# Prologue rescheduling: tile-0 adjacency work split into groups, small loads moved to the Pool queue, fused score-column reduction

A Trainium2 kernel in raw Bass, reviewed for correctness before it was run.

## The reference

~~~python
import numpy as np
import jax
import jax.numpy as jnp
def _softmax(x, axis=-1):
    return jax.nn.softmax(x, axis=axis)
def _gelu(x):
    return jax.nn.gelu(x, approximate=True)
def _silu(x):
    return jax.nn.silu(x)
def _sigmoid(x):
    return jax.nn.sigmoid(x)
def _layernorm(x, axis=-1, eps=1e-05):
    m = jnp.mean(x, axis=axis, keepdims=True)
    v = jnp.var(x, axis=axis, keepdims=True)
    return (x - m) / jnp.sqrt(v + eps)
def _scatter_add(tgt, idx, src, axis=0):
    return tgt.at[idx].add(src)
def _segment_sum(src, seg, n):
    return jax.ops.segment_sum(src, seg, n)
kernel_name = 'mk_adj_resnorm_d1_adj_r2_a66e38'
def setup_inputs(seed: int=0):
    np.random.seed(seed)
    _w = jnp.asarray
    def _rec_inputs():
        import jax
        import jax.numpy as jnp
        _gk = jax.random.key(seed)
        x = -0.0005963 + 1.001 * jax.random.normal(jax.random.fold_in(_gk, 1), (2048, 256), jnp.float32)
        _w = (1.0 + jnp.arange(2048, dtype=jnp.float32)) ** (-0.5)
        _w = _w / _w.mean()
        _pij = jnp.clip(0.0078125 * _w[:, None] * _w[None, :], 0.0, 1.0)
        _a = jax.random.uniform(jax.random.fold_in(_gk, 2), (2048, 2048)) < _pij
        _af = _a.astype(jnp.float32)
        adj = _af
        return (x, adj)
    x, adj = _rec_inputs()
    def _L0_gnn_setup():
        import jax, jax.numpy as jnp
        import numpy as np
        N = 3072
        D_IN = 256
        D_OUT = 256
        DENSITY = 0.005
        key = jax.random.key(seed)
        ks = jax.random.split(key, 12)
        x = jax.random.normal(ks[0], (N, D_IN), dtype=jnp.float32)
        adj_a = (jax.random.uniform(ks[1], (N, N)) < DENSITY).astype(jnp.float32)
        adj_b = (jax.random.uniform(ks[2], (N, N)) < DENSITY).astype(jnp.float32)
        W_sa = jax.random.normal(ks[3], (D_IN, D_OUT), dtype=jnp.float32) * (1.414 / np.sqrt(D_IN + D_OUT))
        a_sa = jax.random.normal(ks[4], (1, 2 * D_OUT), dtype=jnp.float32) * (1.414 / np.sqrt(1 + 2 * D_OUT))
        stdv = 1.0 / np.sqrt(D_OUT)
        W_gcnb = jax.random.uniform(ks[5], (D_IN, D_OUT), minval=-stdv, maxval=stdv, dtype=jnp.float32)
        b_gcnb = jax.random.uniform(ks[6], (D_OUT,), minval=-stdv, maxval=stdv, dtype=jnp.float32)
        s = 1.0 / np.sqrt(2 * D_IN)
        Wa = jax.random.uniform(ks[7], (1, 2 * D_IN), minval=-s, maxval=s, dtype=jnp.float32)
        ba = jax.random.uniform(ks[8], (1,), minval=-s, maxval=s, dtype=jnp.float32)
        Wb = jax.random.uniform(ks[9], (1, 2 * D_IN), minval=-s, maxval=s, dtype=jnp.float32)
        bb = jax.random.uniform(ks[10], (1,), minval=-s, maxval=s, dtype=jnp.float32)
        return {'x': x, 'adj_a': adj_a, 'adj_b': adj_b, 'W_sa': W_sa, 'a_sa': a_sa, 'W_gcnb': W_gcnb, 'b_gcnb': b_gcnb, 'Wa': Wa, 'ba': ba, 'Wb': Wb, 'bb': bb}
    _L0_gnn_all = _L0_gnn_setup()
    _L0_gnn_in = {k: v for k, v in _L0_gnn_all.items() if k in ('W_sa', 'a_sa', 'W_gcnb', 'b_gcnb', 'Wa', 'ba', 'Wb', 'bb')}
    del _L0_gnn_all
    return {'x': x, 'adj': adj, 'L0_gnn_W_sa': _L0_gnn_in['W_sa'], 'L0_gnn_a_sa': _L0_gnn_in['a_sa'], 'L0_gnn_W_gcnb': _L0_gnn_in['W_gcnb'], 'L0_gnn_b_gcnb': _L0_gnn_in['b_gcnb'], 'L0_gnn_Wa': _L0_gnn_in['Wa'], 'L0_gnn_ba': _L0_gnn_in['ba'], 'L0_gnn_Wb': _L0_gnn_in['Wb'], 'L0_gnn_bb': _L0_gnn_in['bb']}
def reference(x, adj, L0_gnn_W_sa, L0_gnn_a_sa, L0_gnn_W_gcnb, L0_gnn_b_gcnb, L0_gnn_Wa, L0_gnn_ba, L0_gnn_Wb, L0_gnn_bb):
    import jax
    import jax.numpy as jnp
    def _L0_gnn_ref(x, adj_a, adj_b, W_sa, a_sa, W_gcnb, b_gcnb, Wa, ba, Wb, bb):
        import jax, jax.numpy as jnp
        import numpy as np
        N = 3072
        D_IN = 256
        D_OUT = 256
        DENSITY = 0.005
        type_sum_a = adj_a @ x
        type_sum_b = adj_b @ x
        attn_a = jax.nn.sigmoid(jnp.concatenate([type_sum_a, x], axis=1) @ Wa.T + ba)
        attn_b = jax.nn.sigmoid(jnp.concatenate([type_sum_b, x], axis=1) @ Wb.T + bb)
        h = x @ W_sa
        Hd = h.shape[1]
        s_left = h @ a_sa[0, :Hd]
        s_right = h @ a_sa[0, Hd:]
        scores = s_left[:, None] + s_right[None, :]
        e = jnp.where(adj_a != 0, jnp.exp(-jax.nn.leaky_relu(scores, 0.01)), 0.0)
        attn = e / (jnp.sum(e, axis=1, keepdims=True) + 1e-05)
        x_a = attn @ h
        x_b = adj_b @ (x @ W_gcnb) + b_gcnb
        return jax.nn.sigmoid(attn_a * x_a + attn_b * x_b)
    x = _layernorm(x + _L0_gnn_ref(x, adj, adj, L0_gnn_W_sa, L0_gnn_a_sa, L0_gnn_W_gcnb, L0_gnn_b_gcnb, L0_gnn_Wa, L0_gnn_ba, L0_gnn_Wb, L0_gnn_bb), axis=-1)
    return x
_drawn_inputs = setup_inputs
def setup_inputs(seed=0):
    import zlib
    import numpy as np
    out = dict(_drawn_inputs(seed))
    spreads = {}
    factors = {'L0_gnn_a_sa': 3.375, 'L0_gnn_b_gcnb': 8.0, 'L0_gnn_Wa': 3.152}
    for name, (base, spread) in spreads.items():
        noise = np.random.default_rng([zlib.crc32(name.encode()), seed]).standard_normal(out[name].shape)
        drawn = base * np.exp(spread * noise) if base else spread * noise
        out[name] = jnp.asarray(drawn.astype(out[name].dtype))
    for name, factor in factors.items():
        out[name] = (out[name] * factor).astype(out[name].dtype)
    return out
~~~

## The kernel before

This version passed the check below.

~~~python
import concourse.bass as bass
from concourse import mybir
from contextlib import ExitStack
def gated_two_relation_gnn_kernel(
    nc: bass.Bass,
    x: bass.AP,
    adj: bass.AP,
    W_sa: bass.AP,
    a_sa: bass.AP,
    W_g: bass.AP,
    b_g: bass.AP,
    Wa: bass.AP,
    ba: bass.AP,
    Wb: bass.AP,
    bb: bass.AP,
    out: bass.AP,
):
    fp32 = mybir.dt.float32
    f32r = mybir.dt.float32r
    u32 = mybir.dt.uint32
    ALU = mybir.AluOpType
    ACT = mybir.ActivationFunctionType
    AX = mybir.AxisListType
    P = 128
    N, D = x.shape
    NT = N // P
    NC = D // P
    S = 32
    B = P // S
    NG = 4
    G = NT // NG
    EW = D + 1
    MW = D + 2
    HW = D + 4
    SLOPE = 0.01
    EPS_DEN, EPS_LN = 1e-05, 1e-05
    x_v = x.rearrange("(b k s) d -> b s k d", b=B, s=S)
    adj_v = adj.rearrange("(b t s) (a n) -> b t a s n", b=B, s=S, a=B)
    out_v = out.rearrange("(b t s) d -> t b s d", b=B, s=S)
    ctx = ExitStack()
    with ctx:
        def sb(name, shape, dt=fp32):
            return ctx.enter_context(nc.sbuf_tensor(name, shape, dt))
        def pb(name):
            return ctx.enter_context(nc.psum_tensor(name, [P, 512], fp32))
        def sem(name):
            return ctx.enter_context(nc.semaphore(name))
        xs = sb("xs", [P, NT, D])
        wsa = sb("wsa", [P, NC, HW])
        wg = sb("wg", [P, NC, MW])
        gate_rows = sb("gate_rows", [4, D])
        a_bc = sb("a_bc", [P, 2, D])
        bg_bc = sb("bg_bc", [P, D])
        gate_bias = sb("gate_bias", [P, 2])
        adj_in = sb("adj_in", [P, 2, B, N // B])
        ident = sb("ident", [P, P])
        ones = sb("ones", [P, P])
        eps = sb("eps", [P, 1])
        minus_half = sb("minus_half", [P, 1])
        x_slot = sb("x_slot", [P, 2, D])
        xT = sb("xT", [P, 2, NC, P])
        hD = sb("hD", [P, NT, EW + 1])
        xw_hi = sb("xw_hi", [P, NT, MW], f32r)
        xw_lo = sb("xw_lo", [P, NT, MW], f32r)
        s_own = sb("s_own", [P, NT, 4])
        gate_own = sb("gate_own", [P, NT, 2])
        wprod = sb("wprod", [P, 2 * NC, D])
        sl_sq = sb("sl_sq", [P, 2, P])
        sl_bc = sb("sl_bc", [P, NT, P])
        adjT = sb("adjT", [P, 2, NT, P])
        maskT = sb("maskT", [P, 2, NT, P], f32r)
        sg = sb("sg", [P, NT, P])
        eT = sb("eT", [P, 2, NT, P])
        gz = sb("gz", [P, 2])
        gt = sb("gt", [P, 2])
        gate = sb("gate", [P, 2])
        den = sb("den", [P, 1])
        rden = sb("rden", [P, 1])
        coef = sb("coef", [P, 1])
        xb_bias = sb("xb_bias", [P, D])
        xb_gated = sb("xb_gated", [P, D])
        mix = sb("mix", [P, D])
        tmix = sb("tmix", [P, D])
        res = sb("res", [P, D])
        stats = sb("stats", [P, 6])
        mean_var = sb("mean_var", [P, 2])
        var_eps = sb("var_eps", [P, 1])
        rstd = sb("rstd", [P, 1])
        y = sb("y", [P, 2, D])
        pT = [pb("pT0"), pb("pT1")]
        pE = [pb("pE0"), pb("pE1")]
        pM = [pb("pM0"), pb("pM1")]
        pS = pb("pS")
        pU = pb("pU")
        x_in = [sem(f"x_in{g}") for g in range(NG)]
        rows_in = sem("rows_in")
        wsa_in = sem("wsa_in")
        wg_in = sem("wg_in")
        small_in = sem("small_in")
        adj_arrived = [sem("adj_arrived0"), sem("adj_arrived1")]
        zeros_set = sem("zeros_set")
        const = sem("const")
        wprod_done = sem("wprod_done")
        wcol_done = sem("wcol_done")
        x_slot_full = sem("x_slot_full")
        xT_made = sem("xT_made")
        xT_copied = sem("xT_copied")
        proj_m_done = sem("proj_m_done")
        proj_done = sem("proj_done")
        gate_cols_made = sem("gate_cols_made")
        gate_cols_copied = sem("gate_cols_copied")
        dc_done = sem("dc_done")
        gate_own_done = sem("gate_own_done")
        hi_done = sem("hi_done")
        s_own_done = sem("s_own_done")
        sq_done = sem("sq_done")
        pE_read = sem("pE_read")
        pM_read = sem("pM_read")
        slT_made = sem("slT_made")
        sl_bc_done = sem("sl_bc_done")
        adjT_done = sem("adjT_done")
        maskT_done = sem("maskT_done")
        sg_done = sem("sg_done")
        sg0_done = sem("sg0_done")
        eT0_done = sem("eT0_done")
        eT_done = sem("eT_done")
        nbr_done = sem("nbr_done")
        att_done = sem("att_done")
        gz_done = sem("gz_done")
        gt_done = sem("gt_done")
        gate_done = sem("gate_done")
        den_done = sem("den_done")
        rden_done = sem("rden_done")
        coef_done = sem("coef_done")
        xb_bias_done = sem("xb_bias_done")
        xb_gated_done = sem("xb_gated_done")
        mix_done = sem("mix_done")
        tmix_done = sem("tmix_done")
        res_done = sem("res_done")
        stats_done = sem("stats_done")
        var_done = sem("var_done")
        var_eps_done = sem("var_eps_done")
        rstd_done = sem("rstd_done")
        y_done = sem("y_done")
        y_out = [sem("y_out0"), sem("y_out1")]
        block = ctx.enter_context(nc.Block())
        def steps(eng, first, last, body):
            pairs = (last - first) // 2
            if pairs > 1:
                with eng.Fori(0, pairs) as r:
                    for t in (first, first + 1):
                        body(r * 2 + t, t % 2, r + t // 2)
            else:
                for t in range(first, first + 2 * pairs):
                    body(t, t % 2, t // 2)
            if (last - first) % 2:
                body(last - 1, (last - 1) % 2, (last - 1) // 2)
        def from_tile(t, n):
            return not isinstance(t, int) or t >= n
        @block.sync
        def _(sp):
            def load_x(g):
                for b in range(B):
                    sp.dma_start(xs[S * b:S * (b + 1), G * g:G * (g + 1), :],
                                 x_v[b, :, G * g:G * (g + 1), :]).then_inc(x_in[g], 16)
            def load(t, slot):
                for b in range(B):
                    sp.dma_start(adj_in[:, slot, b, :],
                                 adj_v[b, t]).then_inc(adj_arrived[slot], 16)
            def store(t, slot):
                sp.wait_ge(y_done, t + 1)
                sp.dma_start(out_v[t], y[:, slot, :]).then_inc(y_out[slot], 16)
            def load_ahead(t, slot, _):
                sp.wait_ge(adjT_done, t + 1)
                load(t + 2, slot)
                if from_tile(t, 2):
                    store(t - 2, slot)
            load_x(0)
            sp.dma_start(wg[:, :, 0:D], W_g.rearrange("(c p) n -> p c n", p=P)).then_inc(wg_in, 16)
            sp.wait_ge(x_in[0], 16 * B)
            for g in range(1, NG):
                load_x(g)
            load(0, 0)
            load(1, 1)
            load_ahead(0, 0, 0)
            load_ahead(1, 1, 0)
            steps(sp, 2, NT - 2, load_ahead)
            for t in range(NT - 4, NT):
                store(t, t % 2)
            for slot in range(2):
                sp.wait_ge(y_out[slot], 16 * (NT // 2))
        @block.gpsimd
        def _(pool):
            nc.gpsimd.memset(ident[:], 0.0).then_inc(zeros_set, 1)
            pool.wait_ge(zeros_set, 1)
            nc.gpsimd.affine_select(out=ident[:], in_=ident[:], compare_op=ALU.not_equal, fill=1.0,
                                    base=0, pattern=[[-1, P]], channel_multiplier=1).then_inc(const, 1)
            nc.gpsimd.memset(ones[:], 1.0).then_inc(const, 1)
            nc.gpsimd.memset(eps[:], EPS_LN).then_inc(const, 1)
            nc.gpsimd.memset(minus_half[:], -0.5).then_inc(const, 1)
            def fill_slot(k, slot):
                if from_tile(k, 4):
                    pool.wait_ge(xT_made, k - 1)
                nc.gpsimd.tensor_copy(x_slot[:, slot, :], xs[:, k, :]).then_inc(x_slot_full, 1)
            def repeat_sl(k, slot):
                pool.wait_ge(s_own_done, k + 1)
                if from_tile(k, 2):
                    pool.wait_ge(slT_made, k - 1)
                nc.gpsimd.tensor_tensor(sl_sq[:, slot, :], ones[:], s_own[:, k, 1:2].to_broadcast([P, P]),
                                        ALU.mult).then_inc(sq_done, 1)
            def fill_and_repeat(k, slot, _):
                fill_slot(k, slot)
                repeat_sl(k - 2, slot)
            pool.wait_ge(const, 4)
            pool.wait_ge(x_in[0], 16 * B)
            fill_slot(2, 0)
            fill_slot(3, 1)
            repeat_sl(0, 0)
            repeat_sl(1, 1)
            for g in range(1, NG):
                pool.wait_ge(x_in[g], 16 * B)
                steps(pool, G * g, G * (g + 1), fill_and_repeat)
            for k in (NT - 2, NT - 1):
                repeat_sl(k, k % 2)
            def inverse_deviation(t, *_):
                pool.wait_ge(var_done, t + 1)
                nc.gpsimd.tensor_tensor(var_eps[:], mean_var[:, 1:2], eps[:], ALU.add).then_inc(var_eps_done, 1)
                pool.wait_ge(var_eps_done, t + 1)
                nc.gpsimd.tensor_tensor(rstd[:], var_eps[:], minus_half[:], ALU.pow).then_inc(rstd_done, 1)
            steps(pool, 0, NT, inverse_deviation)
        @block.scalar
        def _(act):
            act.dma_start(wsa[:, :, 0:D], W_sa.rearrange("(c p) n -> p c n", p=P)).then_inc(wsa_in, 16)
            for n, w in enumerate((Wa, Wb)):
                act.dma_start(gate_rows[n:n + 3:2, :], w.rearrange("o (s n) -> (o s) n", s=2)).then_inc(rows_in, 16)
            act.dma_start(a_bc[:].rearrange("p s n -> p (s n)"), a_sa.to_broadcast([P, 2 * D])).then_inc(wsa_in, 16)
            act.dma_start(bg_bc[:], b_g.rearrange("(o n) -> o n", o=1).to_broadcast([P, D])).then_inc(small_in, 16)
            act.dma_start(gate_bias[:, 0:1], ba.rearrange("(o n) -> o n", o=1).to_broadcast([P, 1])).then_inc(small_in, 16)
            act.dma_start(gate_bias[:, 1:2], bb.rearrange("(o n) -> o n", o=1).to_broadcast([P, 1])).then_inc(small_in, 16)
            act.wait_ge(gate_cols_made, 1)
            cols = pU[:, 0:4 * NC].rearrange("p (c n) -> p c n", c=NC)
            nc.scalar.activation(wg[:, :, D:D + 2], cols[:, :, 0:2], ACT.Copy).then_inc(gate_cols_copied, 1)
            nc.scalar.activation(wsa[:, :, D + 2:D + 4], cols[:, :, 2:4], ACT.Copy).then_inc(gate_cols_copied, 1)
            def projected(k, slot):
                act.wait_ge(proj_m_done, k + 1)
                nc.scalar.activation(xw_hi[:, k, :], pM[slot][:, 0:MW], ACT.Copy).then_inc(hi_done, 1)
                act.wait_ge(proj_done, k + 1)
                nc.scalar.activation(hD[:, k, D:D + 2], pE[slot][:, D:D + 2], ACT.Exp,
                                     scale=SLOPE / (1.0 - SLOPE)).then_inc(dc_done, 1)
            def keep_sl(k):
                act.wait_ge(slT_made, k + 1)
                nc.scalar.activation(sl_bc[:, k, :], pS[:, 0:P], ACT.Copy).then_inc(sl_bc_done, 1)
            def exponentials_0(k):
                act.wait_ge(s_own_done, k + 1)
                nc.scalar.activation(sg[:, k, :], sl_bc[:, 0, :], ACT.Exp, bias=s_own[:, k, 0:1]).then_inc(sg0_done, 1)
            def projected_and_last(k, slot, _):
                projected(k, slot)
                keep_sl(k - 1)
                exponentials_0(k - 1)
            def round_mask(t, slot):
                act.wait_ge(adjT_done, t + 1)
                if from_tile(t, 2):
                    act.wait_ge(att_done, t - 1)
                nc.scalar.activation(maskT[:, slot].rearrange("p k i -> p (k i)"),
                                     adjT[:, slot].rearrange("p k i -> p (k i)"), ACT.Copy).then_inc(maskT_done, 1)
            def exponentials(t):
                if from_tile(t, 2):
                    act.wait_ge(eT_done, t - 1)
                else:
                    act.wait_ge(eT0_done, NG)
                for k in range(NT):
                    last = nc.scalar.activation(sg[:, k, :], sl_bc[:, t, :], ACT.Exp, bias=s_own[:, k, 0:1])
                last.then_inc(sg_done, 1)
            def gates(t):
                act.wait_ge(gz_done, t + 1)
                nc.scalar.activation(gt[:], gz[:], ACT.Tanh, scale=0.5).then_inc(gt_done, 1)
            def squash(t):
                act.wait_ge(mix_done, t + 1)
                nc.scalar.activation(tmix[:], mix[:], ACT.Tanh, scale=0.5).then_inc(tmix_done, 1)
            projected(0, 0)
            projected(1, 1)
            keep_sl(0)
            act.wait_ge(sl_bc_done, 1)
            exponentials_0(0)
            steps(act, 2, NT // 2, projected_and_last)
            round_mask(0, 0)
            steps(act, NT // 2, NT, projected_and_last)
            exponentials_0(NT - 1)
            round_mask(1, 1)
            keep_sl(NT - 1)
            act.wait_ge(sl_bc_done, NT)
            exponentials(1)
            def beside_sums(t, slot, _):
                round_mask(t + 1, 1 - slot)
                gates(t - 1)
                exponentials(t + 1)
                squash(t - 1)
            steps(act, 1, NT - 1, beside_sums)
            for t in (NT - 2, NT - 1):
                gates(t)
                squash(t)
        @block.vector
        def _(dve):
            def copy_xT(k, slot):
                dve.wait_ge(xT_made, k + 1)
                if from_tile(k, 2):
                    dve.wait_ge(proj_done, k - 1)
                nc.vector.tensor_copy(xT[:, slot].rearrange("p c i -> p (c i)"), pT[slot][:, 0:D]).then_inc(xT_copied, 1)
            def projected(k, slot):
                dve.wait_ge(hi_done, k + 1)
                nc.vector.tensor_tensor(xw_lo[:, k, :], pM[slot][:, 0:MW], xw_hi[:, k, :].bitcast(fp32),
                                        ALU.subtract).then_inc(pM_read, 1)
                dve.wait_ge(dc_done, k + 1)
                nc.vector.tensor_copy(s_own[:, k, :], pE[slot][:, D:HW]).then_inc(s_own_done, 1)
                nc.vector.tensor_scalar(hD[:, k, 0:D], pE[slot][:, 0:D], hD[:, k, D:D + 1], None,
                                        ALU.mult).then_inc(pE_read, 1)
            def copy_and_projected(k, slot, _):
                copy_xT(k + 1, 1 - slot)
                projected(k, slot)
            def transpose_adj(t, slot, half):
                dve.wait_ge(adj_arrived[slot], half * (16 * B) + 16 * B)
                if from_tile(t, 2):
                    dve.wait_ge(maskT_done, t - 1)
                nc.vector.transpose(adjT[:, slot].bitcast(u32).rearrange("p k (b s) -> p b k s", b=B),
                                    adj_in[:, slot].bitcast(u32).rearrange("p b (k r) -> p b k r", r=S)
                                    ).then_inc(adjT_done, 1)
            copy_xT(0, 0)
            dve.wait_ge(wsa_in, 32)
            n = 0
            for c in range(NC):
                for side, col in ((1, D), (0, D + 1)):
                    nc.vector.scalar_tensor_tensor(wprod[:, n, :], wsa[:, c, 0:D], SLOPE - 1.0, a_bc[:, side, :],
                                                   ALU.mult, ALU.mult).then_inc(wprod_done, 1)
                    n += 1
                    dve.wait_ge(wprod_done, n)
                    nc.vector.reduce_sum(wsa[:, c, col:col + 1], wprod[:, n - 1, :], axis=AX.X).then_inc(wcol_done, 1)
            copy_and_projected(0, 0, 0)
            copy_and_projected(1, 1, 0)
            steps(dve, 2, NT // 2 - 2, copy_and_projected)
            transpose_adj(0, 0, 0)
            steps(dve, NT // 2 - 2, NT - 1, copy_and_projected)
            transpose_adj(1, 1, 0)
            projected(NT - 1, 1)
            dve.wait_ge(maskT_done, 1)
            for g in range(NG):
                dve.wait_ge(sg0_done, G * (g + 1))
                part = slice(G * g, G * (g + 1))
                last = nc.vector.scalar_tensor_tensor(
                    eT[:, 0, part].rearrange("p k i -> p (k i)"), sg[:, part].rearrange("p k i -> p (k i)"), 1.0,
                    maskT[:, 0, part].bitcast(fp32).rearrange("p k i -> p (k i)"), ALU.min, ALU.mult)
                last.then_inc(eT0_done, 1)
            dve.wait_ge(small_in, 48)
            dve.wait_ge(s_own_done, NT)
            nc.vector.tensor_tensor(gate_own[:], s_own[:, :, 2:4],
                                    gate_bias[:].unsqueeze(1).to_broadcast([P, NT, 2]), ALU.add).then_inc(gate_own_done, 1)
            def weigh(t, slot):
                dve.wait_ge(sg_done, t)
                dve.wait_ge(maskT_done, t + 1)
                if from_tile(t, 2):
                    dve.wait_ge(att_done, t - 1)
                flat = "p k i -> p (k i)"
                nc.vector.scalar_tensor_tensor(eT[:, slot].rearrange(flat), sg[:].rearrange(flat), 1.0,
                                               maskT[:, slot].bitcast(fp32).rearrange(flat),
                                               ALU.min, ALU.mult).then_inc(eT_done, 1)
            def gate_logits(t, slot):
                dve.wait_ge(nbr_done, t + 1)
                nc.vector.tensor_tensor(gz[:], pM[slot][:, D:D + 2], gate_own[:, t, :], ALU.add).then_inc(gz_done, 1)
            def gated_neighbours(t, slot):
                dve.wait_ge(gt_done, t + 1)
                nc.vector.tensor_scalar(gate[:], gt[:], 0.5, 0.5, ALU.mult, ALU.add).then_inc(gate_done, 1)
                dve.wait_ge(gate_done, t + 1)
                nc.vector.tensor_scalar(xb_bias[:], bg_bc[:], gate[:, 1:2], None, ALU.mult).then_inc(xb_bias_done, 1)
                dve.wait_ge(xb_bias_done, t + 1)
                nc.vector.scalar_tensor_tensor(xb_gated[:], pM[slot][:, 0:D], gate[:, 1:2], xb_bias[:],
                                               ALU.mult, ALU.add).then_inc(xb_gated_done, 1)
            def mix_sums(t, slot):
                dve.wait_ge(att_done, t + 1)
                nc.vector.tensor_scalar(den[:], pE[slot][:, D:D + 1], hD[:, t, D + 1:D + 2], EPS_DEN,
                                        ALU.mult, ALU.add).then_inc(den_done, 1)
                dve.wait_ge(den_done, t + 1)
                nc.vector.reciprocal(rden[:], den[:]).then_inc(rden_done, 1)
                dve.wait_ge(rden_done, t + 1)
                nc.vector.tensor_scalar(coef[:], gate[:, 0:1], hD[:, t, D + 1:D + 2], rden[:, 0:1],
                                        ALU.mult, ALU.mult).then_inc(coef_done, 1)
                dve.wait_ge(coef_done, t + 1)
                nc.vector.scalar_tensor_tensor(mix[:], pE[slot][:, 0:D], coef[:, 0:1], xb_gated[:],
                                               ALU.mult, ALU.add).then_inc(mix_done, 1)
            def residual(t):
                dve.wait_ge(tmix_done, t + 1)
                nc.vector.scalar_tensor_tensor(res[:], tmix[:], 0.5, xs[:, t, :], ALU.mult, ALU.add).then_inc(res_done, 1)
                dve.wait_ge(res_done, t + 1)
                nc.vector.bn_stats(stats[:], res[:]).then_inc(stats_done, 1)
            def variance(t):
                nc.vector.bn_aggr(mean_var[:], stats[:]).then_inc(var_done, 1)
            def normalise(t, slot, half):
                dve.wait_ge(rstd_done, t + 1)
                if from_tile(t, 2):
                    dve.wait_ge(y_out[slot], half * 16)
                nc.vector.tensor_scalar(y[:, slot, :], res[:], mean_var[:, 0:1], rstd[:, 0:1],
                                        ALU.subtract, ALU.mult).then_inc(y_done, 1)
            transpose_adj(2, 0, 1)
            dve.wait_ge(gate_own_done, 1)
            weigh(1, 1)
            def beside_sums(t, slot, half):
                gate_logits(t - 1, 1 - slot)
                if from_tile(t, 2):
                    normalise(t - 2, slot, half - 1)
                gated_neighbours(t - 1, 1 - slot)
                mix_sums(t - 1, 1 - slot)
                if not isinstance(t, int) or t + 2 < NT:
                    transpose_adj(t + 2, slot, half + 1)
                residual(t - 1)
                dve.wait_ge(stats_done, t)
                weigh(t + 1, 1 - slot)
                variance(t - 1)
            for t in (1, 2, 3):
                beside_sums(t, t % 2, t // 2)
            steps(dve, 4, NT - 2, beside_sums)
            beside_sums(NT - 2, 0, NT // 2 - 1)
            normalise(NT - 3, 1, NT // 2 - 2)
            for t in (NT - 2, NT - 1):
                gate_logits(t, t % 2)
                gated_neighbours(t, t % 2)
                mix_sums(t, t % 2)
                residual(t)
                dve.wait_ge(stats_done, t + 1)
                variance(t)
                normalise(t, t % 2, t // 2)
        @block.tensor
        def _(pe):
            def transpose_x(k, slot):
                if from_tile(k, 2):
                    pe.wait_ge(x_slot_full, k - 1)
                    pe.wait_ge(xT_copied, k - 1)
                    tile = x_slot[:, slot, :]
                else:
                    pe.wait_ge(x_in[0], 16 * B)
                    tile = xs[:, k, :]
                for c in range(NC):
                    last = nc.tensor.transpose(pT[slot][:, c * P:(c + 1) * P], tile[:, c * P:(c + 1) * P], ident[:])
                last.then_inc(xT_made, 1)
            def project(k, slot):
                pe.wait_ge(xT_copied, k + 1)
                if from_tile(k, 2):
                    pe.wait_ge(pE_read, k - 1)
                    pe.wait_ge(pM_read, k - 1)
                for c in range(NC):
                    last = nc.tensor.matmul(pM[slot][:, 0:MW], xT[:, slot, c, :], wg[:, c, :],
                                            start=c == 0, stop=c == NC - 1)
                last.then_inc(proj_m_done, 1)
                if not from_tile(k, 1):
                    pe.wait_ge(wcol_done, 2 * NC)
                for c in range(NC):
                    last = nc.tensor.matmul(pE[slot][:, 0:HW], xT[:, slot, c, :], wsa[:, c, :], start=c == 0, stop=c == NC - 1)
                last.then_inc(proj_done, 1)
            def transpose_sl(k, slot):
                pe.wait_ge(sq_done, k + 1)
                if from_tile(k, 1):
                    pe.wait_ge(sl_bc_done, k)
                nc.tensor.transpose(pS[:, 0:P], sl_sq[:, slot, :], ident[:]).then_inc(slT_made, 1)
            def all_three(k, slot, _):
                transpose_x(k + 1, 1 - slot)
                project(k, slot)
                transpose_sl(k - 1, 1 - slot)
            def neighbour_sums(t, slot):
                pe.wait_ge(maskT_done, t + 1)
                if from_tile(t, 2):
                    pe.wait_ge(xb_gated_done, t - 1)
                for k in range(NT):
                    if isinstance(t, int) and t == 0 and k == NT - 1:
                        pe.wait_ge(hi_done, NT)
                        pe.wait_ge(pM_read, NT)
                    nc.tensor.matmul(pM[slot][:, 0:MW], maskT[:, slot, k, :], xw_hi[:, k, :], start=k == 0, stop=False)
                    last = nc.tensor.matmul(pM[slot][:, 0:MW], maskT[:, slot, k, :], xw_lo[:, k, :],
                                            start=False, stop=k == NT - 1)
                last.then_inc(nbr_done, 1)
            def attention_sums(t, slot):
                if from_tile(t, 1):
                    pe.wait_ge(eT_done, t)
                if from_tile(t, 2):
                    pe.wait_ge(mix_done, t - 1)
                for k in range(NT):
                    if isinstance(t, int) and t == 0 and k % G == 0:
                        pe.wait_ge(eT0_done, k // G + 1)
                    last = nc.tensor.matmul(pE[slot][:, 0:EW], eT[:, slot, k, :], hD[:, k, 0:EW],
                                            start=k == 0, stop=k == NT - 1)
                last.then_inc(att_done, 1)
            def beside_copies(t, slot, _):
                neighbour_sums(t, slot)
                attention_sums(t, slot)
            pe.wait_ge(const, 4)
            pe.wait_ge(rows_in, 32)
            for c in range(NC):
                last = nc.tensor.matmul(pU[:, 4 * c:4 * c + 4], gate_rows[0:4, c * P:(c + 1) * P], ident[0:4, 0:4],
                                        start=True, stop=True)
            last.then_inc(gate_cols_made, 1)
            transpose_x(0, 0)
            transpose_x(1, 1)
            pe.wait_ge(wg_in, 16)
            pe.wait_ge(gate_cols_copied, 2)
            project(0, 0)
            all_three(1, 1, 0)
            steps(pe, 2, NT - 1, all_three)
            project(NT - 1, 1)
            transpose_sl(NT - 2, 0)
            pe.wait_ge(pE_read, NT - 1)
            pe.wait_ge(pM_read, NT - 1)
            neighbour_sums(0, 0)
            transpose_sl(NT - 1, 1)
            attention_sums(0, 0)
            beside_copies(1, 1, 0)
            steps(pe, 2, NT - 1, beside_copies)
            neighbour_sums(NT - 1, 1)
            attention_sums(NT - 1, 1)
_INS = ['x', 'adj', 'L0_gnn_W_sa', 'L0_gnn_a_sa', 'L0_gnn_W_gcnb', 'L0_gnn_b_gcnb', 'L0_gnn_Wa', 'L0_gnn_ba',
        'L0_gnn_Wb', 'L0_gnn_bb']
_OUT_SHAPE, _OUT_DTYPE = (2048, 256), 'float32'
def kernel(**inputs):
    import numpy as _np
    import concourse.bacc as _bacc
    from concourse import mybir as _mybir
    from concourse.bass_utils import run_bass_kernel_spmd as _run
    nc = _bacc.Bacc("TRN2", target_bir_lowering=False, num_devices=1)
    arrays, args = {}, []
    for name in _INS:
        a = _np.ascontiguousarray(inputs[name])
        arrays[f"in_{name}_dram"] = a
        args.append(nc.dram_tensor(f"in_{name}_dram", a.shape, _mybir.dt.from_np(a.dtype), kind="ExternalInput").ap())
    args.append(nc.dram_tensor("out_dram", _OUT_SHAPE, _mybir.dt.from_np(_np.dtype(_OUT_DTYPE)),
                               kind="ExternalOutput").ap())
    gated_two_relation_gnn_kernel(nc, *args)
    r = _run(nc, [arrays], core_ids=[0])
    return r.results[0]["out_dram"]
~~~

## The change

The change shortens the stretch before the steady loop. Tile 0's adjacency transpose and its rounding to `maskT` are cut into `NG` groups of `G` blocks and interleaved with the projection tiles, under new semaphores `adjT0_done` and `maskT0_done`. The small weight and bias loads go out on the Pool queue, the exponential table is warmed early through `scratch`, and each product-and-sum for the score columns becomes one instruction with `accum_out`. `repeat_sl` trails `fill_slot` by four tiles, so that filling `x_slot` no longer waits on early scores.

~~~diff
--- before.py
+++ after.py
@@ -56,8 +56,9 @@
         ident = sb("ident", [P, P])
         ones = sb("ones", [P, P])
         eps = sb("eps", [P, 1])
         minus_half = sb("minus_half", [P, 1])
+        scratch = sb("scratch", [P, 1])
         x_slot = sb("x_slot", [P, 2, D])
         xT = sb("xT", [P, 2, NC, P])
         hD = sb("hD", [P, NT, EW + 1])
         xw_hi = sb("xw_hi", [P, NT, MW], f32r)
@@ -94,14 +95,14 @@
         pU = pb("pU")
         x_in = [sem(f"x_in{g}") for g in range(NG)]
         rows_in = sem("rows_in")
         wsa_in = sem("wsa_in")
+        a_in = sem("a_in")
         wg_in = sem("wg_in")
         small_in = sem("small_in")
         adj_arrived = [sem("adj_arrived0"), sem("adj_arrived1")]
         zeros_set = sem("zeros_set")
         const = sem("const")
-        wprod_done = sem("wprod_done")
         wcol_done = sem("wcol_done")
         x_slot_full = sem("x_slot_full")
         xT_made = sem("xT_made")
         xT_copied = sem("xT_copied")
@@ -117,9 +118,11 @@
         pE_read = sem("pE_read")
         pM_read = sem("pM_read")
         slT_made = sem("slT_made")
         sl_bc_done = sem("sl_bc_done")
+        adjT0_done = sem("adjT0_done")
         adjT_done = sem("adjT_done")
+        maskT0_done = sem("maskT0_done")
         maskT_done = sem("maskT_done")
         sg_done = sem("sg_done")
         sg0_done = sem("sg0_done")
         eT0_done = sem("eT0_done")
@@ -170,9 +173,12 @@
             def store(t, slot):
                 sp.wait_ge(y_done, t + 1)
                 sp.dma_start(out_v[t], y[:, slot, :]).then_inc(y_out[slot], 16)
             def load_ahead(t, slot, _):
-                sp.wait_ge(adjT_done, t + 1)
+                if from_tile(t, 1):
+                    sp.wait_ge(adjT_done, t)
+                else:
+                    sp.wait_ge(adjT0_done, NG)
                 load(t + 2, slot)
                 if from_tile(t, 2):
                     store(t - 2, slot)
             load_x(0)
@@ -190,15 +196,21 @@
             for slot in range(2):
                 sp.wait_ge(y_out[slot], 16 * (NT // 2))
         @block.gpsimd
         def _(pool):
+            for n, w in enumerate((Wa, Wb)):
+                pool.dma_start(gate_rows[n:n + 3:2, :], w.rearrange("o (s n) -> (o s) n", s=2)).then_inc(rows_in, 16)
+            pool.dma_start(a_bc[:].rearrange("p s n -> p (s n)"), a_sa.to_broadcast([P, 2 * D])).then_inc(a_in, 16)
             nc.gpsimd.memset(ident[:], 0.0).then_inc(zeros_set, 1)
             pool.wait_ge(zeros_set, 1)
             nc.gpsimd.affine_select(out=ident[:], in_=ident[:], compare_op=ALU.not_equal, fill=1.0,
                                     base=0, pattern=[[-1, P]], channel_multiplier=1).then_inc(const, 1)
             nc.gpsimd.memset(ones[:], 1.0).then_inc(const, 1)
             nc.gpsimd.memset(eps[:], EPS_LN).then_inc(const, 1)
             nc.gpsimd.memset(minus_half[:], -0.5).then_inc(const, 1)
+            pool.dma_start(bg_bc[:], b_g.rearrange("(o n) -> o n", o=1).to_broadcast([P, D])).then_inc(small_in, 16)
+            pool.dma_start(gate_bias[:, 0:1], ba.rearrange("(o n) -> o n", o=1).to_broadcast([P, 1])).then_inc(small_in, 16)
+            pool.dma_start(gate_bias[:, 1:2], bb.rearrange("(o n) -> o n", o=1).to_broadcast([P, 1])).then_inc(small_in, 16)
             def fill_slot(k, slot):
                 if from_tile(k, 4):
                     pool.wait_ge(xT_made, k - 1)
                 nc.gpsimd.tensor_copy(x_slot[:, slot, :], xs[:, k, :]).then_inc(x_slot_full, 1)
@@ -209,19 +221,22 @@
                 nc.gpsimd.tensor_tensor(sl_sq[:, slot, :], ones[:], s_own[:, k, 1:2].to_broadcast([P, P]),
                                         ALU.mult).then_inc(sq_done, 1)
             def fill_and_repeat(k, slot, _):
                 fill_slot(k, slot)
-                repeat_sl(k - 2, slot)
+                repeat_sl(k - 4, slot)
             pool.wait_ge(const, 4)
             pool.wait_ge(x_in[0], 16 * B)
             fill_slot(2, 0)
             fill_slot(3, 1)
-            repeat_sl(0, 0)
-            repeat_sl(1, 1)
             for g in range(1, NG):
                 pool.wait_ge(x_in[g], 16 * B)
-                steps(pool, G * g, G * (g + 1), fill_and_repeat)
-            for k in (NT - 2, NT - 1):
+                if g == 1:
+                    for k in range(G, G + 2):
+                        fill_and_repeat(k, k % 2, k // 2)
+                    steps(pool, G + 2, 2 * G, fill_and_repeat)
+                else:
+                    steps(pool, G * g, G * (g + 1), fill_and_repeat)
+            for k in range(NT - 4, NT):
                 repeat_sl(k, k % 2)
             def inverse_deviation(t, *_):
                 pool.wait_ge(var_done, t + 1)
                 nc.gpsimd.tensor_tensor(var_eps[:], mean_var[:, 1:2], eps[:], ALU.add).then_inc(var_eps_done, 1)
@@ -230,14 +245,10 @@
             steps(pool, 0, NT, inverse_deviation)
         @block.scalar
         def _(act):
             act.dma_start(wsa[:, :, 0:D], W_sa.rearrange("(c p) n -> p c n", p=P)).then_inc(wsa_in, 16)
-            for n, w in enumerate((Wa, Wb)):
-                act.dma_start(gate_rows[n:n + 3:2, :], w.rearrange("o (s n) -> (o s) n", s=2)).then_inc(rows_in, 16)
-            act.dma_start(a_bc[:].rearrange("p s n -> p (s n)"), a_sa.to_broadcast([P, 2 * D])).then_inc(wsa_in, 16)
-            act.dma_start(bg_bc[:], b_g.rearrange("(o n) -> o n", o=1).to_broadcast([P, D])).then_inc(small_in, 16)
-            act.dma_start(gate_bias[:, 0:1], ba.rearrange("(o n) -> o n", o=1).to_broadcast([P, 1])).then_inc(small_in, 16)
-            act.dma_start(gate_bias[:, 1:2], bb.rearrange("(o n) -> o n", o=1).to_broadcast([P, 1])).then_inc(small_in, 16)
+            act.wait_ge(const, 4)
+            nc.scalar.activation(scratch[:], eps[:], ACT.Exp)
             act.wait_ge(gate_cols_made, 1)
             cols = pU[:, 0:4 * NC].rearrange("p (c n) -> p c n", c=NC)
             nc.scalar.activation(wg[:, :, D:D + 2], cols[:, :, 0:2], ACT.Copy).then_inc(gate_cols_copied, 1)
             nc.scalar.activation(wsa[:, :, D + 2:D + 4], cols[:, :, 2:4], ACT.Copy).then_inc(gate_cols_copied, 1)
@@ -257,9 +268,9 @@
                 projected(k, slot)
                 keep_sl(k - 1)
                 exponentials_0(k - 1)
             def round_mask(t, slot):
-                act.wait_ge(adjT_done, t + 1)
+                act.wait_ge(adjT_done, t)
                 if from_tile(t, 2):
                     act.wait_ge(att_done, t - 1)
                 nc.scalar.activation(maskT[:, slot].rearrange("p k i -> p (k i)"),
                                      adjT[:, slot].rearrange("p k i -> p (k i)"), ACT.Copy).then_inc(maskT_done, 1)
@@ -281,14 +292,18 @@
             projected(1, 1)
             keep_sl(0)
             act.wait_ge(sl_bc_done, 1)
             exponentials_0(0)
-            steps(act, 2, NT // 2, projected_and_last)
-            round_mask(0, 0)
-            steps(act, NT // 2, NT, projected_and_last)
+            steps(act, 2, G, projected_and_last)
+            for g in range(NG):
+                act.wait_ge(adjT0_done, g + 1)
+                part = slice(G * g, G * (g + 1))
+                nc.scalar.activation(maskT[:, 0, part].rearrange("p k i -> p (k i)"),
+                                     adjT[:, 0, part].rearrange("p k i -> p (k i)"), ACT.Copy).then_inc(maskT0_done, 1)
+                steps(act, G * (g + 1), min(G * (g + 2), NT), projected_and_last)
             exponentials_0(NT - 1)
+            keep_sl(NT - 1)
             round_mask(1, 1)
-            keep_sl(NT - 1)
             act.wait_ge(sl_bc_done, NT)
             exponentials(1)
             def beside_sums(t, slot, _):
                 round_mask(t + 1, 1 - slot)
@@ -318,33 +333,36 @@
                 copy_xT(k + 1, 1 - slot)
                 projected(k, slot)
             def transpose_adj(t, slot, half):
                 dve.wait_ge(adj_arrived[slot], half * (16 * B) + 16 * B)
-                if from_tile(t, 2):
-                    dve.wait_ge(maskT_done, t - 1)
+                if from_tile(t, 3):
+                    dve.wait_ge(maskT_done, t - 2)
                 nc.vector.transpose(adjT[:, slot].bitcast(u32).rearrange("p k (b s) -> p b k s", b=B),
                                     adj_in[:, slot].bitcast(u32).rearrange("p b (k r) -> p b k r", r=S)
                                     ).then_inc(adjT_done, 1)
             copy_xT(0, 0)
-            dve.wait_ge(wsa_in, 32)
-            n = 0
+            dve.wait_ge(wsa_in, 16)
+            dve.wait_ge(a_in, 16)
             for c in range(NC):
                 for side, col in ((1, D), (0, D + 1)):
-                    nc.vector.scalar_tensor_tensor(wprod[:, n, :], wsa[:, c, 0:D], SLOPE - 1.0, a_bc[:, side, :],
-                                                   ALU.mult, ALU.mult).then_inc(wprod_done, 1)
-                    n += 1
-                    dve.wait_ge(wprod_done, n)
-                    nc.vector.reduce_sum(wsa[:, c, col:col + 1], wprod[:, n - 1, :], axis=AX.X).then_inc(wcol_done, 1)
+                    nc.vector.scalar_tensor_tensor(wprod[:, 2 * c + side, :], wsa[:, c, 0:D], SLOPE - 1.0,
+                                                   a_bc[:, side, :], ALU.mult, ALU.mult,
+                                                   accum_out=wsa[:, c, col:col + 1]).then_inc(wcol_done, 1)
             copy_and_projected(0, 0, 0)
             copy_and_projected(1, 1, 0)
-            steps(dve, 2, NT // 2 - 2, copy_and_projected)
-            transpose_adj(0, 0, 0)
-            steps(dve, NT // 2 - 2, NT - 1, copy_and_projected)
-            transpose_adj(1, 1, 0)
+            steps(dve, 2, G, copy_and_projected)
+            for g in range(NG):
+                if g == 0:
+                    dve.wait_ge(adj_arrived[0], 16 * B)
+                part = slice(G * g, G * (g + 1))
+                nc.vector.transpose(adjT[:, 0, part].bitcast(u32).rearrange("p k (b s) -> p b k s", b=B),
+                                    adj_in[:, 0, :, S * G * g:S * G * (g + 1)].bitcast(u32)
+                                    .rearrange("p b (k r) -> p b k r", r=S)).then_inc(adjT0_done, 1)
+                steps(dve, G * (g + 1), min(G * (g + 2), NT - 1), copy_and_projected)
             projected(NT - 1, 1)
-            dve.wait_ge(maskT_done, 1)
             for g in range(NG):
                 dve.wait_ge(sg0_done, G * (g + 1))
+                dve.wait_ge(maskT0_done, g + 1)
                 part = slice(G * g, G * (g + 1))
                 last = nc.vector.scalar_tensor_tensor(
                     eT[:, 0, part].rearrange("p k i -> p (k i)"), sg[:, part].rearrange("p k i -> p (k i)"), 1.0,
                     maskT[:, 0, part].bitcast(fp32).rearrange("p k i -> p (k i)"), ALU.min, ALU.mult)
@@ -354,9 +372,9 @@
             nc.vector.tensor_tensor(gate_own[:], s_own[:, :, 2:4],
                                     gate_bias[:].unsqueeze(1).to_broadcast([P, NT, 2]), ALU.add).then_inc(gate_own_done, 1)
             def weigh(t, slot):
                 dve.wait_ge(sg_done, t)
-                dve.wait_ge(maskT_done, t + 1)
+                dve.wait_ge(maskT_done, t)
                 if from_tile(t, 2):
                     dve.wait_ge(att_done, t - 1)
                 flat = "p k i -> p (k i)"
                 nc.vector.scalar_tensor_tensor(eT[:, slot].rearrange(flat), sg[:].rearrange(flat), 1.0,
@@ -397,11 +415,12 @@
                 if from_tile(t, 2):
                     dve.wait_ge(y_out[slot], half * 16)
                 nc.vector.tensor_scalar(y[:, slot, :], res[:], mean_var[:, 0:1], rstd[:, 0:1],
                                         ALU.subtract, ALU.mult).then_inc(y_done, 1)
-            transpose_adj(2, 0, 1)
+            transpose_adj(1, 1, 0)
             dve.wait_ge(gate_own_done, 1)
             weigh(1, 1)
+            transpose_adj(2, 0, 1)
             def beside_sums(t, slot, half):
                 gate_logits(t - 1, 1 - slot)
                 if from_tile(t, 2):
                     normalise(t - 2, slot, half - 1)
@@ -462,9 +481,12 @@
                 transpose_x(k + 1, 1 - slot)
                 project(k, slot)
                 transpose_sl(k - 1, 1 - slot)
             def neighbour_sums(t, slot):
-                pe.wait_ge(maskT_done, t + 1)
+                if from_tile(t, 1):
+                    pe.wait_ge(maskT_done, t)
+                else:
+                    pe.wait_ge(maskT0_done, NG)
                 if from_tile(t, 2):
                     pe.wait_ge(xb_gated_done, t - 1)
                 for k in range(NT):
                     if isinstance(t, int) and t == 0 and k == NT - 1:
~~~

## The check

The check is the build for the chip, then a run in the instruction-level simulator with its race detector on. The run must end, and the outputs must be finite and agree with the reference within bounds. The ways it can end:

A. it passes
B. a data race: two accesses to the same memory (SBUF, PSUM or DRAM) that nothing orders, a PSUM bank conflict among them
C. a semaphore race: a wait that different increments can meet, or an increment or clear that is not ordered with a wait and can change what the wait sees
D. deadlock or hang: instructions wait on each other for ever, whether the build finds the cycle, the simulator stops, or the run times out
E. NaN or inf turns up in an output or on the way
F. wrong values: finite, but they differ from the reference by more than the check allows
G. a read of memory that was never written or still holds another tile's data, or an access out of bounds
H. the build refuses the kernel: no space, an operand or instruction that the hardware rules do not allow, or a check of the builder such as low-precision accumulation
I. the chip stops the program with an error

## The review, before the run

Constants: NT=16, G=4, NG=4, B=4, S=32, NC=2.

**Small loads: safe.** `rows_in` reaches 32 from two DMAs and `small_in` reaches 48 from three. `wsa_in` and `a_in` reach 16 each, and DVE waits on both. PE reads `wsa` only after `wcol_done` reaches 4 and `gate_cols_copied` reaches 2. The `scratch` exponential waits for `const` 4, and `scratch` is never read.

**Fused reduction: probably safe.** The four `wprod` rows `2 * c + side` are distinct. `accum_out` columns D and D+1 lie outside the `0:D` input. What remains is whether the builder accepts `accum_out` here and sums with it.

**Pool lag: safe.** Tiles 4 to 15 carry `repeat_sl(0..11)` and the tail carries 12 to 15. `fill_slot(k)` needs `transpose_x(k-2)`. PE reaches that after `transpose_sl(k-5)`, which the previous Pool step already fed. There is no cycle.

**Renumbered semaphores: safe.** `adjT_done` and `maskT_done` now count from tile 1, and every wait dropped by one. `transpose_adj(2)` has no mask wait, but DVE has passed `maskT0_done` 4 in the `eT0` loop. SP's reload of slot 0 waits for `adjT0_done` 4. The group slice `S * G * g:S * G * (g + 1)` covers 128 columns, which is four blocks, and matches `part`.

**Loop bounds: the weak place.** ACT's group loop ends with `steps(16, 16)`, which is empty. DVE's is `steps(dve, G * (g + 1), min(G * (g + 2), NT - 1), copy_and_projected)`:
- g=0 gives (4, 8).
- g=1 gives (8, 12).
- g=2 gives (12, 15), which runs 12, 13 and 14.
- g=3 gives first=16 and last=min(20, 15)=15, so last is below first.

In `steps`, `pairs` is -1 // 2 = -1 and `range(16, 14)` is empty. But `(last - first) % 2` is (-1) % 2, which Python evaluates to 1. So `body(last - 1, ...)` runs `copy_and_projected(14, 0, 7)` a second time, after the fourth adjacency transpose.

Consequences on DVE:
- `copy_xT(15, 1)` repeats and overwrites `xT[:, 1]`. Its waits are `xT_made` 16 and `proj_done` 14, so `project(13)` is the last reader it is ordered after. PE's `project(15, 1)` reads the same slot once `xT_copied` reaches 16, which the first copy supplied. Nothing orders that read with the second write. The bytes are the same, but the accesses are unordered.
- `projected(14, 0)` repeats. It rewrites `s_own[:, 14]` while Pool's `repeat_sl(14)` and ACT's `exponentials_0(14)` were released by the first write. It also rereads `pM[0]`. PE enters `neighbour_sums(0, 0)` on `pM_read` 15, already met, and writes that bank. This is also a PSUM conflict between TensorE and VectorE, which the Trainium skill's "PSUM — Partial Sum Buffer" page says the hardware does not arbitrate.
- Every count is one high. `s_own_done` reaches 16 before `s_own[:, 15]` is written, so `repeat_sl(15)` and `exponentials_0(15)` may read it unwritten. `pM_read` 16 likewise no longer proves that `xw_lo[:, 15]` exists.

No wait is left short, so there is no hang. Each affected semaphore is incremented by DVE alone in program order, so this is not an ambiguous increment. Unwritten reads are possible, but the repeated `copy_xT(15)` comes first in DVE order and already conflicts with PE. A data race should therefore be the first report.

Least trusted: the g=3 call of `steps` in the DVE group loop.

Chances: A 3%, B 83%, C 2%, D 2%, E 2%, F 1%, G 4%, H 3%, I 0%.

Forecast: B

## The result

The version failed with a data race.

~~~text
RaceCondition: Single-core race (core 0)
WRITE(xT) without proper synchronization with prior op READ(xT) which is PE instruction #111, but this WRITE is only synchronized with PE instructions through #107.
Prior Instruction I-1433 :  PE Matmult out=[dt.float32@pE1_set:[[512, 128], [1, 260]]] in=[dt.float32@wsa_set:[[520, 128], [1, 260]], dt.float32@xT_set+256:[[512, 128], [1, 128]]] start_tensor_calc=True stop_tensor_calc=False tile_size=(128, 128) tile_position=(0, 0) 
Current Instruction I-1000 : DVE TensorCopy wait:S[proj_done]>=14 out=[dt.float32@xT_set+256:[[512, 128], [1, 256]]] in=[dt.float32@pT1_set:[[512, 128], [1, 256]]]  update:S[xT_copied]++1
~~~

## The repair

A later version passed the same check. Against the failing version:

~~~diff
--- before.py
+++ after.py
@@ -148,7 +148,7 @@
         y_out = [sem("y_out0"), sem("y_out1")]
         block = ctx.enter_context(nc.Block())
         def steps(eng, first, last, body):
-            pairs = (last - first) // 2
+            pairs = max(last - first, 0) // 2
             if pairs > 1:
                 with eng.Fori(0, pairs) as r:
                     for t in (first, first + 1):
@@ -156,7 +156,7 @@
             else:
                 for t in range(first, first + 2 * pairs):
                     body(t, t % 2, t // 2)
-            if (last - first) % 2:
+            if first < last and (last - first) % 2:
                 body(last - 1, (last - 1) % 2, (last - 1) // 2)
         def from_tile(t, n):
             return not isinstance(t, int) or t >= n
~~~

## Which parts matter

Each of these was run through the same check:

- only the part of the repair at lines 151 to 151 (from `pairs = (last - first) // 2`) of the failing version: failed with a data race, as before
- only the part of the repair at lines 159 to 159 (from `if (last - first) % 2:`) of the failing version: passed the check

## Why

**The fault.** DVE's new group loop ends each trip with `steps(dve, G * (g + 1), min(G * (g + 2), NT - 1), copy_and_projected)`. With `G` = 4 and `NT` = 16 its ranges are (4, 8), (8, 12), (12, 15) and (16, 15). The `min` caps `last`, but nothing caps `first`, so the range at g=3 is reversed.

In the failing `steps`, `pairs = (last - first) // 2` gives -1 // 2 = -1. The `pairs > 1` branch is skipped and `range(first, first + 2 * pairs)` is `range(16, 14)`, which is empty.

The tail test `if (last - first) % 2:` is (-1) % 2. Python returns 1, so `body(last - 1, ...)` runs tile 14. The g=2 range had already run tile 14 as its own odd tail.

**From there to the message.** The first `copy_and_projected(14, 0, 7)` contains `copy_xT(15, 1)`, which takes `xT_copied` to 16. PE's `project(15, 1)` waits for just that count of `xT_copied`, beside `pE_read` and `pM_read` 14, and may then start reading `xT[:, 1]`. The second `copy_and_projected(14, 0, 7)` issues `copy_xT(15, 1)` again. Its wait `dve.wait_ge(proj_done, k - 1)` is `proj_done` >= 14, as printed in the message, and it writes the slot that `project(15, 1)` reads.

The instruction numbers agree, counting one PE instruction per `nc.tensor` call:
- two gate-column matmuls, four from `transpose_x(0, 0)` and `transpose_x(1, 1)`, and four in `project(0, 0)` make 10;
- each `all_three` is 2 + 4 + 1 = 7, so tiles 1 to 14 end at 108;
- in `project(15, 1)`, 109 and 110 write `pM`, and 111 is the first `wsa` matmul. It writes `pE1`, starts accumulation and reads `xT` at offset 256.

Number 107 is the last matmul of `project(14, 0)`. By this reading DVE knows of it through ACT: the first `projected(14, 0)` waited for `dc_done` 15, and ACT's exponential waited for `proj_done` 15. DVE does not wait on anything from `project(15, 1)` until `projected(NT - 1, 1)`, which follows the repeat.

**The repair.** The changed tail test, `if first < last and (last - first) % 2:`, is false for (16, 15), so the repeated body is never emitted. The run of parts decides: this line alone passed.

The other line, `pairs = max(last - first, 0) // 2`, failed alone with a data race. It turns -1 into 0, and `range(16, 16)` is as empty as `range(16, 14)`. It has no part in this fault.

The guard is a cure. It removes the extra instructions and with them the extra increments of `xT_copied`, `pM_read`, `s_own_done` and `pE_read`, so each again counts one increment per tile. It adds no wait and hides no access.

**What is not settled.** The tool stopped at the first conflict. The other consequences follow from the code but were not reported by any run. They include the rewritten `s_own[:, 14]`, `hD[:, 14]` and `xw_lo[:, 14]`, the second read of `pM[0]` beside `neighbour_sums(0, 0)`, and the counts that release tile 15's readers early. Capping `first` at the call instead of in `steps` should work too; not run.

## On a chip

The reported write alone should do little harm, because by the code it puts the same transposed values back into `xT`. The same repeated body could do real harm: its read of `pM[0]` can meet `neighbour_sums(0, 0)` writing that bank, which the Trainium skill's "PSUM — Partial Sum Buffer" page says raises `PSUM_COLLISION` and can return wrong data, and the early counts can release readers of tile 15 before its data exists. This rests on the code and that page, depends on timing, and was not run on a chip.

## The review in hindsight

The review was right in letter and place. The deciding step was working out all four ranges of the DVE group loop with numbers and then evaluating (-1) % 2 as Python does, rather than taking a reversed range to be empty. It then put the repeated `copy_xT(15, 1)` first in DVE order and predicted the `xT` conflict with `project(15, 1)`, which is what the tool reported.

Two steps were thinner than they should be. The order was argued only from the copy's own waits, ending at `project(13)`. That is the last ordered reader of slot 1, but the message's #107 is the end of `project(14, 0)`, known through `dc_done`; the conclusion does not change. Also, `neighbour_sums(0, 0)` was said to enter on `pM_read` 15, without its further wait `pe.wait_ge(maskT0_done, NG)`. That gate does not depend on the repeated body, since the fourth adjacency transpose comes before it, so the hazard stands.

## What to carry to other kernels

When a loop is cut into groups and the upper bound is clamped with `min`, work out first and last for the final group: the lower bound can pass the clamp. A helper that takes a remainder of `last - first` must be checked for negative lengths, because in Python (-1) % 2 is 1 and one extra body is emitted. One extra body can repeat writes that nothing orders, and it puts the semaphores it increments ahead of their count, so later waits may no longer prove what they did.
